# A change to a kernel

A Trainium2 kernel in raw Bass. Each change is traced through the code before it is run; then its result is given, and at the end why.

## The inputs

The reference program's inputs, by name, type and shape:

~~~text
L0_attn_x: float32 [2, 1024, 128]
L0_attn_w_down_q: float32 [64, 128]
L0_attn_w_down_kv: float32 [64, 128]
L0_attn_w_up_q: float32 [1024, 64]
L0_attn_w_up_k: float32 [1024, 64]
L0_attn_w_up_v: float32 [1024, 64]
L0_attn_w_out: float32 [128, 1024]
L0_attn_ln_scale: float32 [128]
L0_attn_ln_bias: float32 [128]
L0_ffn_gate_w: float32 [128, 8]
L0_ffn_gate_b: float32 [8]
L0_ffn_w1: float32 [8, 128, 512]
L0_ffn_b1: float32 [8, 512]
L0_ffn_w2: float32 [8, 512, 128]
L0_ffn_b2: float32 [8, 128]
L0_c: float32 [2, 128]
L0_wmod: float32 [128, 768]
~~~

## The kernel

This version passes the check below. Parts that the changes do not touch are left out, as marked.

~~~python
from contextlib import ExitStack
import numpy as np
import concourse.bass as bass
from concourse import mybir
ALU = mybir.AluOpType
ACT = mybir.ActivationFunctionType
AX = mybir.AxisListType
F32 = mybir.dt.float32
F32R = mybir.dt.float32r
I32 = mybir.dt.int32
P = 128
B, S, D = 2, 1024, 128
H, DH, LAT = 16, 64, 64
NT = B * S // P
TB = S // P
HP = H // 2
NPAIR = B * HP
HALF = 512
NSTEP = 2 * TB
E, F = 8, 512
NSL = TB + E - 1
GS = 3
NG = B * NSL // GS
NA = 4
WROW = 2 * F + F // P + D
EPS = 1e-5
SCALE = 0.125
def ge(eng, sem, value):
    if not (isinstance(value, int) and value <= 0):
        eng.wait_ge(sem, value)
def ge_all(eng, *waits):
    for _, v in waits:
        if not isinstance(v, int):
            eng.compute_val(v)
    for sem, v in waits:
        ge(eng, sem, v)
def build(nc, t, out, dbg=None):
    ctx = ExitStack()
    with ctx:
        def sb(name, shape, dt=F32):
            return ctx.enter_context(nc.sbuf_tensor(name, shape, dt))
        def pb(name, shape=(P, HALF), dt=F32):
            return ctx.enter_context(nc.psum_tensor(name, list(shape), dt))
        def sem(name):
            return ctx.enter_context(nc.semaphore(name))
# ... lines 46 to 70 left out
        us = sb("us", [P, 2, S])
# ... lines 72 to 87 left out
        rd_dram = nc.dram_tensor("rd_dram", [2, 2, HALF], F32, kind="Internal").ap()
        xs_dram = [nc.dram_tensor(f"xs_dram{b}", [NSL * P, D], F32, kind="Internal").ap() for b in range(B)]
        ys_dram = [nc.dram_tensor(f"ys_dram{b}", [NSL * P, D], F32, kind="Internal").ap() for b in range(B)]
        flat = lambda a: a.rearrange("p a n -> p (a n)")
        wuv_sb = us[0:64, 0, :].rearrange("p (h l) -> p h l", h=H)
        wo_sb = flat(vs[0:64, :, :]).rearrange("p (h d) -> p h d", h=H)
# ... lines 94 to 153 left out
        def n_score(p, st, h):
            return 32 * p + 2 * st + h + 1
        def n_add(p, st, h):
            half, kt = divmod(st, TB)
            if last(p):
                return (0 if h else 28 * p) + 7 * half + max(kt, 1)
            return 28 * p + 14 * half + 2 * (max(kt, 1) - 1) + h + 1
        def wait_adds(eng, p, st, heads):
            for h in heads:
                if last(p) and h == 1:
                    eng.wait_ge(s["adx"], n_add(p, st, h))
                elif last(p) or h == heads[-1]:
                    eng.wait_ge(s["add"], n_add(p, st, h))
        def x_use(what, p, k):
            place = {("up", 0): 0, ("up", 1): 1, ("up", 2): 2, ("up", 3): 3, ("den", 1): 4,
                     ("out", 0): 5, ("den", 0): 6, ("out", 1): 7}[what, k]
            at = p - 2 if what == "up" else p if (what, k) == ("den", 0) else p + 1
            if isinstance(at, int):
                if at < 0:
                    return 4 * p + k
                if at == 0:
                    return 4 * 2 + (k if what == "up" else 4)
                if at == NPAIR:
                    return 8 * (NPAIR - 2) + 5 + 8 + {4: 0, 5: 1, 7: 2}[place]
                if at >= NPAIR - 2:
                    return 8 * (NPAIR - 2) + 5 + 4 * (at - NPAIR + 2) + place - 4
            return 8 * at + 5 + place
        def step_before(p, st, n):
            st -= n
            if st < 0:
                p, st = p - 1, st + NSTEP
            return None if isinstance(p, int) and p < 0 else (p, st)
        def pairs(eng, body):
            body(0, 0)
            with eng.Fori(1, NPAIR - 3, 2) as p:
                body(p, 1)
                body(p + 1, 0)
            for q in range(NPAIR - 3, NPAIR):
                body(q, q % 2)
        def is_first(p):
            return isinstance(p, int) and p == 0
        def last(p, n=1):
            return isinstance(p, int) and p >= NPAIR - n
        MAXN = [0, 0, 0, 2] + [3] * 10 + [0] * 2
        UP_STEPS = (1, 2, 3, 4)
        DEN1, OUT0, DEN0, OUT1 = 5, 7, 10, 13
        NACT = 2
        ROPE = []
        for n in range(4):
            ROPE += [(n, 0), (n, 1), (n, 2)]
            if n >= NACT:
                ROPE.append((n, 3))
            if n:
                ROPE.append((n - 1, 4))
        ROPE.append((3, 4))
        NROPE = len(ROPE)
        ROPE_STEPS = {5: 1, 6: 1, 7: 1, 8: 1, 9: 1, 10: 1, 11: 1, 12: 1, 13: 2, 14: 4, 15: 4}
        ACT_ROPE = {8: 0, 11: 1}
        LAST_ADD = 12
        T_H2, T_LG = 6, 8
        T_BANK = [ps_s[0], ps_s[1], ps_m[1], ps_o]
        C_BANK = [ps_s[2], ps_s[3], ps_s[0], ps_s[1]]
        @block.tensor
        def _(pe):
            pe.wait_ge(s["crep"], 1)
            pe.wait_ge(d_mod, 16)
            for b in range(B):
                for n in range(2):
                    nc.tensor.matmul(ps_s[2 * b + n][:, 0:3 * D], c_rep[:, b, :], wmod_sb[:, n * 3 * D:(n + 1) * 3 * D],
                                     start=True, stop=True).then_inc(s["modps"], 1)
            pe.wait_ge(d_vo, 32)
            for n, bank in enumerate((ps_m[1], ps_o)):
                for j in range(4):
                    for h in range(2):
                        head = 2 * (4 * n + j) + h
                        ins = nc.tensor.matmul(bank[64 * h:64 * h + 64, j * P:(j + 1) * P], wuv_sb[:, head, :],
                                               wo_sb[:, head, :], start=True, stop=True)
                ins.then_inc(s["gps"], 1)
            def latents(b):
# ... lines 233 to 239 left out
                for n in range(4 * b, 4 * b + 4):
# ... lines 241 to 243 left out
                    nc.tensor.matmul(C_BANK[n % 4][:], wd_sb[:, w, :], hT[:, b * S + half * HALF:b * S + (half + 1) * HALF],
                                     start=True, stop=True).then_inc(s["cps"], 1)
                ge(pe, s["lev"], b)
                for n in range(TB):
                    k = b * TB + n
                    ins = nc.tensor.matmul(ps_m[0][:, n * LAT:(n + 1) * LAT], hT[:, k * P:(k + 1) * P],
                                           wd_sb[:, 1, 0:LAT], start=True, stop=True)
                ins.then_inc(s["lps"], 1)
            def up(q, j):
                w, half = divmod(j, 2)
                ge(pe, s["xev"], x_use("up", q, j))
                if j == 0:
                    pe.wait_ge(s["wsp"], 2 * (q + 1))
                c = (cq, ck)[w][:, bass.ds((q // HP) * S + half * HALF, HALF)]
                nc.tensor.matmul(ps_x[:], wh[:, w, :], c, start=True, stop=False)
                nc.tensor.matmul(ps_x[:], wl[:, w, :], c, start=False, stop=True).then_inc(s["xps"], 1)
            def maxima(q, par, n):
                h, r = divmod(n, 16)
# ... lines 262 to 266 left out
                nc.tensor.matmul(ps_m[n % 2][:], qs[:, qt, :], kk[:, par, h, kh * HALF:(kh + 1) * HALF],
                                 start=True, stop=True).then_inc(s["maxps"], 1)
            def score(p, par, st, h):
                half, kt = divmod(st, TB)
                if st == 0:
                    pe.wait_ge(d_ql[h], 16 * (p + 1))
                    pe.wait_ge(d_kh[h], 16 * (p + 1))
                before = step_before(p, st, 2)
                if before:
                    ge(pe, s["exp"], n_score(*before, h))
                bank = ps_s[2 * (st % 2) + h]
                nc.tensor.matmul(bank[:], kk[:, par, h, kt * P:(kt + 1) * P], qq[:, par, h, half * HALF:(half + 1) * HALF],
                                 start=True, stop=False)
                if st == 0:
                    pe.wait_ge(d_m[h], 16 * (p + 1))
                nc.tensor.matmul(bank[:], k2[0:65, par, h, kt * P:(kt + 1) * P], q2[0:65, par, h, half * HALF:(half + 1) * HALF],
                                 start=False, stop=True).then_inc(s["scores"], 1)
            def pv(p, par, st):
                half, kt = divmod(st, TB)
# ... lines 286 to 294 left out
            def denominators(p, half):
                ge(pe, s["xev"], x_use("den", p, half))
                wait_adds(pe, p, TB * half + TB - 1, (0, 1))
                for h in range(2):
                    ins = nc.tensor.matmul(ps_x[32 * h:32 * h + 32, :], ones[:, 0:32], acc[:, half, h, :], start=True, stop=True)
                ins.then_inc(s["xps"], 1)
            def outputs(p, half):
                ge(pe, s["xev"], x_use("out", p, half))
                pe.wait_ge(s["mul"], 2 * p + half + 1)
                for n in range(4):
                    ins = nc.tensor.matmul(ps_x[:, n * P:(n + 1) * P], ou[:, half, n * P:(n + 1) * P],
                                           g_all[:, p // HP, p % HP, :], start=True, stop=True)
                ins.then_inc(s["xps"], 1)
            pe.wait_ge(s["init"], 1)
# ... lines 309 to 320 left out
            pe.wait_ge(s["gfold"], 2)
            def h2_features(b):
                pe.wait_ge(s["h2x"], b + 1)
                for g in range(2):
                    for n in range(4):
                        ins = nc.tensor.transpose(ps_m[g][:, n * P:(n + 1) * P], h2[:, TB * b + 4 * g + n, :], ident[:])
                    ins.then_inc(s["h2tp"], 1)
            def logits(b):
                pe.wait_ge(s["h2te"], 2 * b + 2)
                for n in range(TB):
                    ins = nc.tensor.matmul(ps_m[0][:, n * E:(n + 1) * E], h2T[:, n * P:(n + 1) * P], gw_sb[:],
                                           start=True, stop=True)
                ins.then_inc(s["lgp"], 1)
            def counts_before(b):
                pe.wait_ge(s["cnt"], b + 1)
                last_tile = rt[b][:, 9, :].rearrange("p (e t) -> p e t", e=E)[:, :, TB - 1]
                nc.tensor.matmul(ps_m[1][:, 0:E], tri[:], last_tile, start=True, stop=True)
                nc.tensor.matmul(ps_m[1][:, E:2 * E], ones_sq[:], last_tile, start=True, stop=True).then_inc(s["pre"], 1)
            def pair(p, par):
                for st in range(NSTEP):
                    if last(p):
                        if st == 0:
                            pe.wait_ge(s["maxr"], 32 * NPAIR)
                            h2_features(0)
                        if st == 3:
                            logits(0)
                        if st == 10:
                            counts_before(0)
                    todo = [] if last(p) else list(range(sum(MAXN[:st]), sum(MAXN[:st + 1])))
                    score(p, par, st, 0)
                    for n in todo[:1]:
                        maxima(p + 1, 1 - par, n)
                    score(p, par, st, 1)
                    for n in todo[1:2]:
                        maxima(p + 1, 1 - par, n)
                    if st > 0:
                        pv(p, par, st - 1)
                    elif not is_first(p):
                        pv(p - 1, 1 - par, NSTEP - 1)
                    for n in todo[2:]:
                        maxima(p + 1, 1 - par, n)
                    if st in UP_STEPS and not last(p, 2):
                        up(p + 2, st - UP_STEPS[0])
                    if not is_first(p):
                        if st == DEN1:
                            denominators(p - 1, 1)
                        if st == OUT0:
                            outputs(p - 1, 0)
                        if st == OUT1:
                            outputs(p - 1, 1)
                    if st == DEN0:
                        denominators(p, 0)
            pairs(pe, pair)
            pv(NPAIR - 1, 1, NSTEP - 1)
            ge(pe, s["xev"], x_use("den", NPAIR - 1, 1))
            wait_adds(pe, NPAIR - 1, NSTEP - 1, (0, 1))
            for h in range(2):
                ins = nc.tensor.matmul(ps_x[64 * h:64 * h + 64, :], ones[:], acc[:, 1, h, :], start=True, stop=True)
            ins.then_inc(s["xps"], 1)
            def slots_T(i, k):
                g = i // GS
                if i % GS == 0:
                    pe.wait_ge(d_xs[g % 2], 16 * (k // (2 * GS) + 1))
                ge(pe, s["xte"], k)
                nc.tensor.transpose(ps_s[2][:, 0:P], xs[:, g % 2, i % GS, :], ident[:]).then_inc(s["xtp"], 1)
            def up_e(i, k):
                pe.wait_ge(s["xte"], k + 1)
                pe.wait_ge(d_wp[i], 16 * (k // (2 * GS) + 1))
                ge(pe, s["hev"], k - 1)
                for c in range(4):
                    ins = nc.tensor.matmul(ps_s[i % 2][:, c * P:(c + 1) * P], w1_sb[i][:, c * P:(c + 1) * P], xT[i % 2],
                                           start=True, stop=True)
                ins.then_inc(s["hps"], 1)
            def down_e(i, k):
                pe.wait_ge(s["hev"], k + 1)
                ge(pe, s["yev"], k)
                for c in range(4):
                    ins = nc.tensor.matmul(ps_s[3][:, 0:D], hid[i % 2][:, c * P:(c + 1) * P],
                                           w2_sb[i][:, c * P:(c + 1) * P], start=(c == 0), stop=(c == 3))
                ins.then_inc(s["yo"], 1)
            def tiles(k0, begin=False, end=False, between=None):
                for i in range(2 * GS):
                    if i == 0 and begin:
                        slots_T(0, 0)
                    up_e(i, k0 + i)
                    if not (end and i == 2 * GS - 1):
                        slots_T((i + 1) % (2 * GS), k0 + i + 1)
                    if not (begin and i == 0):
                        down_e((i - 1) % (2 * GS), k0 + i - 1)
                    if between and i in between:
                        between[i]()
                if end:
                    down_e(2 * GS - 1, k0 + 2 * GS - 1)
            pe.wait_ge(s["exp"], 32 * NPAIR)
            tiles(0, begin=True, between={0: lambda: outputs(NPAIR - 1, 0), 1: lambda: outputs(NPAIR - 1, 1)})
            tiles(2 * GS, between={T_H2 - 2 * GS: lambda: h2_features(1), T_LG - 2 * GS: lambda: logits(1)})
            counts_before(1)
            with pe.Fori(2, NG // 2 - 1) as g2:
                tiles(g2 * (2 * GS))
            tiles(2 * GS * (NG // 2 - 1), end=True)
        @block.scalar
        def _(act):
            act.wait_ge(d_in, 16)
            nc.scalar.activation(c_e[:, 0, :], c_col[:], ACT.Exp, scale=-1.0).then_inc(s["silu"], 1)
            def root(n):
                b = n % 2
                act.wait_ge(s["rq"], n + 1)
                nc.scalar.activation(sd[:, 1, b * TB:(b + 1) * TB], sd[:, 0, b * TB:(b + 1) * TB], ACT.Sqrt).then_inc(s["rs"], 1)
            root(0)
            root(1)
            for n in range(4):
                act.wait_ge(s["modps"], n + 1)
                dst = mod[:, n // 2, 3 * (n % 2):3 * (n % 2) + 3, :].rearrange("p a d -> p (a d)")
                nc.scalar.copy(dst, ps_s[n][:, 0:3 * D]).then_inc(s["modsb"], 1)
            act.wait_ge(s["nrm"], 1)
            for k in range(TB, NT):
                ins = nc.scalar.activation(h0[:, k, :], x_sb[:, k, :], ACT.Identity, scale=sd[:, 0, k:k + 1],
                                           bias=nmr[:, k - TB:k - TB + 1])
# ... lines 439 to 443 left out
            def features(g):
                if g == 0:
                    act.wait_ge(d_lns, 16)
                act.wait_ge(s["trp"], g + 1)
                nc.scalar.activation(hT[:, g * HALF:(g + 1) * HALF], T_BANK[g][:], ACT.Identity,
                                     bias=lns[:, 1:2], scale=lns[:, 0:1]).then_inc(s["tre"], 1)
            def upper(n):
                half, w = divmod(n % 4, 2)
                c = (n // 4) * S + half * HALF
                act.wait_ge(s["cps"], n + 1)
                nc.scalar.copy((cq, ck)[w][:, c:c + HALF], C_BANK[n % 4][:]).then_inc(s["cev"], 1)
            def values_out(b):
                act.wait_ge(s["lps"], b + 1)
                nc.scalar.copy(c_all[:, TB * b:TB * b + TB, :].rearrange("p a l -> p (a l)"), ps_m[0][:]).then_inc(s["lev"], 1)
            def up_out(q, j):
                w, half = divmod(j, 2)
                act.wait_ge(s["xps"], x_use("up", q, j) + 1)
                if j == 0:
                    ge(act, s["rope"], NROPE * q)
                nc.scalar.copy(us[:, w, half * HALF:(half + 1) * HALF], ps_x[:]).then_inc(s["xev"], 1)
            def upper_rot(q, n):
                w, half = divmod(n, 2)
                act.wait_ge(s["rope"], NROPE * q + ROPE.index((n, 2)) + 1)
                c = slice(half * HALF, (half + 1) * HALF)
                nc.scalar.copy(xh[:, w, c], us[:, w, c]).then_inc(s["xhc"], 1)
# ... lines 469 to 478 left out
            def o_out(p, half):
                act.wait_ge(s["pv"], 16 * p + 8 * half + 8)
                if not is_first(p):
                    act.wait_ge(s["xps"], x_use("out", p - 1, half) + 1)
                nc.scalar.copy(ou[:, half, :], ps_o[:]).then_inc(s["oev"], 1)
            def den_out(p, half):
                act.wait_ge(s["xps"], x_use("den", p, half) + 1)
                ge(act, d_d1, 32 * (2 * p + half))
                nc.scalar.copy(den[:], ps_x[0:64, :]).then_inc(s["xev"], 1)
# ... lines 488 to 507 left out
            for j in range(4):
                up_out(1, j)
            for n in range(NACT):
                upper_rot(1, n)
            def h2T_out(b):
                for g in range(2):
                    act.wait_ge(s["h2tp"], 2 * b + g + 1)
                    nc.scalar.copy(h2T[:, g * HALF:(g + 1) * HALF], ps_m[g][:]).then_inc(s["h2te"], 1)
            def exp_logits(b):
                act.wait_ge(s["lgx"], b + 1)
                nc.scalar.activation(rt[b][:, 1, :], rt[b][:, 0, :], ACT.Exp).then_inc(s["ex2"], 1)
            def pair(p, par):
                for st in range(NSTEP):
                    expo(p, st, 0)
                    expo(p, st, 1)
                    if last(p):
                        if st == 0:
                            h2T_out(0)
                        if st == 5:
                            exp_logits(0)
                    if st == 0 and not is_first(p):
                        o_out(p - 1, 1)
                    if st == 8:
                        o_out(p, 0)
                    if st in UP_STEPS and not last(p, 2):
                        up_out(p + 2, st - UP_STEPS[0])
                    if st == DEN1 and not is_first(p):
                        den_out(p - 1, 1)
                    if st == DEN0:
                        den_out(p, 0)
                    if st in ACT_ROPE and not last(p, 2):
                        upper_rot(p + 2, ACT_ROPE[st])
            pairs(act, pair)
            def hidden(i, k):
                act.wait_ge(s["hps"], k + 1)
                ge(act, s["yo"], k - 1)
                for c in range(4):
                    ins = nc.scalar.activation(hid[i % 2][:, c * P:(c + 1) * P], ps_s[i % 2][:, c * P:(c + 1) * P], ACT.Relu,
                                               bias=b1_sb[i][:, c:c + 1])
                ins.then_inc(s["hev"], 1)
            def slots_out(i, k):
                act.wait_ge(s["xtp"], k + 1)
                ge(act, s["hps"], k - 1)
                nc.scalar.copy(xT[i % 2], ps_s[2][:, 0:P]).then_inc(s["xte"], 1)
            def y_out(i, k):
                act.wait_ge(s["yo"], k + 1)
                ge(act, d_ys[i // GS], 16 * (k // (2 * GS)))
                nc.scalar.copy(ys[:, i // GS, i % GS, :], ps_s[3][:, 0:D]).then_inc(s["yev"], 1)
            slots_out(0, 0)
            for k in range(NA * GS):
                hidden(k % (2 * GS), k)
                if k + 1 < NA * GS:
                    slots_out((k + 1) % (2 * GS), k + 1)
                if k:
                    y_out((k - 1) % (2 * GS), k - 1)
                if k == T_H2:
                    h2T_out(1)
                if k == NA * GS - 1:
                    exp_logits(1)
            y_out((NA * GS - 1) % (2 * GS), NA * GS - 1)
            with act.Fori(NA // 2, NG // 2) as g2:
                for i in range(2 * GS):
                    hidden(i, g2 * (2 * GS) + i)
        @block.gpsimd
        def _(pool):
            V = nc.gpsimd
            V.memset(ident[:], 0.0).then_inc(s["pool"], 1)
            pool.wait_ge(s["pool"], 1)
            V.affine_select(out=ident[:], in_=ident[:], compare_op=ALU.not_equal, fill=1.0, base=0,
                            pattern=[[-1, P]], channel_multiplier=1).then_inc(s["init"], 1)
            V.memset(ones_sq[:], 1.0)
            V.memset(half_neg[:], -0.5)
            V.memset(again[:], 1.0).then_inc(s["pool"], 1)
            V.memset(zero[:], 0.0).then_inc(s["pool"], 1)
            pool.wait_ge(s["pool"], 3)
            V.memset(again[:].rearrange("p (e t) -> p e t", e=E)[:, :, 0:1], 0.0)
            V.affine_select(out=tri[:], in_=ones_sq[:], compare_op=ALU.is_gt, fill=0.0, base=0,
                            pattern=[[1, P]], channel_multiplier=-1)
            V.iota(rev[:], [[-1, E]], base=E, channel_multiplier=0, allow_small_or_imprecise_dtypes=True)
            V.iota(thr[:], [[P, TB]], base=0, channel_multiplier=0, allow_small_or_imprecise_dtypes=True)
            V.iota(tix[:], [[1, NSL]], base=0, channel_multiplier=0,
                   allow_small_or_imprecise_dtypes=True).then_inc(s["init"], 1)
            def split(q):
                pool.wait_ge(d_w, 16 * (q + 1))
# ... lines 592 to 612 left out
            def add(p, st, h):
                half, kt = divmod(st, TB)
                pool.wait_ge(s["exp"], n_score(p, st, h))
                if kt == 1:
                    first = probs[:, (st - 1) % 4, h, :]
                    if not is_first(p):
                        pool.wait_ge(s["xps"], x_use("den", p - 1, half) + 1)
                else:
                    first = acc[:, half, h, :]
                    pool.wait_ge(s["add"], n_add(p, st, h) - (1 if last(p) else 2))
                V.tensor_tensor(acc[:, half, h, :], first, probs[:, st % 4, h, :], ALU.add).then_inc(s["add"], 1)
            def inverse_root(b):
                v = sd[:, 0, b * TB:(b + 1) * TB]
                pool.wait_ge(s["lnq"], b + 1)
                V.tensor_tensor(v, v, half_neg[:], ALU.pow).then_inc(s["lnr"], 1)
            def scatter(b):
                pool.wait_ge(d_zero, 16 * B)
                pool.wait_ge(s["sc"], 2 * b + 1)
                pool.wait_ge(s["xwx"], b + 1)
                for k in range(b * TB, (b + 1) * TB):
                    nc.gpsimd.indirect_dma_start(out=xs_dram[b], out_offset=bass.IndirectOffsetOnAxis(ap=slot[:, k:k + 1], axis=0),
                                                 in_=xw[:, k, :], in_offset=None).then_inc(d_sc, 16)
            pool.wait_ge(s["gfold"], 2)
            def pair(p, par):
                for st in range(NSTEP):
                    if st % TB and not (last(p) and st > LAST_ADD):
                        add(p, st, 0)
                        if not last(p):
                            add(p, st, 1)
                    if last(p, 2) and not last(p) and st == 9:
                        inverse_root(0)
                    if st == TB and not last(p, 3):
                        split(p + 3)
            pairs(pool, pair)
            def add_b2(k):
                i = k % (2 * GS)
                pool.wait_ge(s["yev"], k + 1)
                y = ys[:, i // GS, i % GS, :]
                V.tensor_tensor(y, y, b2_sb[i], ALU.add).then_inc(s["yoe"], 1)
            scatter(0)
            for k in range(NA * GS):
                add_b2(k)
                if k == 2:
                    inverse_root(1)
            scatter(1)
            for b in range(B):
                groups = NG // B * (b + 1)
                for n in range(2):
                    pool.wait_ge(d_ys[n], 16 * ((groups + 1 - n) // 2))
                for k in range(b * TB, (b + 1) * TB):
                    nc.gpsimd.indirect_dma_start(out=yg[:, k, :], out_offset=None, in_=ys_dram[b],
                                                 in_offset=bass.IndirectOffsetOnAxis(ap=slot[:, k:k + 1], axis=0)
                                                 ).then_inc(d_yg[k // 4], 16)
        @block.vector
        def _(dve):
            seq = [0]
            V = nc.vector
            def then(ins):
                seq[0] += 1
                ins.then_inc(s["dve"], 1)
                dve.wait_ge(s["dve"], seq[0])
            V.memset(ones[:], 1.0)
            V.memset(k2[64:65, :, :, :].bitcast(F32), 1.0).then_inc(s["c"], 1)
            def statistics(src, tiles):
                for k in tiles:
                    ins = V.bn_stats(bst[:, k, :], src[:, k, :])
                then(ins)
                for k in tiles:
                    ins = V.bn_aggr(mv[:, k, :], bst[:, k, :])
                then(ins)
                ts = slice(tiles[0], tiles[-1] + 1)
                V.tensor_scalar_add(sd[:, 0, ts], mv[:, ts, 1], EPS).then_inc(s["rq"], 1)
            def inverse(tiles, n):
                ts = slice(tiles[0], tiles[-1] + 1)
                dve.wait_ge(s["rs"], n)
                then(V.reciprocal(sd[:, 0, ts], sd[:, 1, ts]))
            def normalise(dst, src, tiles):
                for k in tiles:
                    ins = V.tensor_scalar(dst[:, k, :], src[:, k, :], mv[:, k, 0:1], sd[:, 0, k:k + 1],
                                          ALU.subtract, ALU.mult)
                    if dst is hn:
                        ins.then_inc(s["nxt"], 1)
                return ins
            def bias(tiles):
                ts = slice(tiles[0], tiles[-1] + 1)
                V.scalar_tensor_tensor(out=nmr[:], in0=mv[:, ts, 0], scalar=-1.0, in1=sd[:, 0, ts],
                                       op0=ALU.mult, op1=ALU.mult).then_inc(s["nrm"], 1)
# ... lines 700 to 736 left out
            def lower(n):
                half, w = divmod(n % 4, 2)
                c = slice((n // 4) * S + half * HALF, (n // 4) * S + (half + 1) * HALF)
                dst = (cq, ck)[w][64:128, c]
                dve.wait_ge(s["cev"], n + 1)
                V.tensor_tensor(dst, C_BANK[n % 4][64:128, :], dst.bitcast(F32), ALU.subtract).then_inc(s["csub"], 1)
# ... lines 743 to 746 left out
            def rope(q, n, step):
                w, half = divmod(n, 2)
                c = slice(half * HALF, (half + 1) * HALF)
                before = lambda i: dve.wait_ge(s["rope"], NROPE * q + ROPE.index((n, i)) + 1)
                if step == 0:
                    if half == 0:
# ... lines 753 to 769 left out
            def reduce_max(q, n):
                h, r = divmod(n, 16)
                qt, kh = divmod(r, 2)
                dve.wait_ge(s["maxps"], 32 * q + n + 1)
                if r == 0:
                    ge(dve, s["nm"], 2 * q + h - 1)
                V.reduce_max(mx[:, h, kh, qt:qt + 1], ps_m[n % 2][:], AX.X).then_inc(s["maxr"], 1)
            def neg_max(q, h):
                dve.wait_ge(s["maxr"], 32 * q + 16 * (h + 1))
                ge(dve, d_m[h], 16 * q)
                V.tensor_reduce(nm[:, h, :], mx[:, h, :, :].rearrange("p k t -> p t k"), AX.X, ALU.max,
                                negate=True).then_inc(s["nm"], 1)
            def recip(p, half):
                dve.wait_ge(d_d1, 32 * (2 * p + half + 1))
                V.reciprocal(rc[:, half, :, :], denc[:, half, :, :]).then_inc(s["rcp"], 1)
            def divide(p, half):
                dve.wait_ge(d_d3, 32 * (2 * p + half + 1))
                dve.wait_ge(s["oev"], 2 * p + half + 1)
                V.tensor_tensor(ou[:, half, :], ou[:, half, :], rr[:, half, :], ALU.mult).then_inc(s["mul"], 1)
            def out_add(p, half):
                dve.wait_ge(s["xps"], x_use("out", p, half) + 1)
                xt = x_sb[:, bass.ds((p // HP) * TB + 4 * half, 4), :]
                V.tensor_tensor(xt, xt, ps_x[:].rearrange("p (t d) -> p t d", d=D), ALU.add).then_inc(s["xev"], 1)
# ... lines 793 to 811 left out
            def add_sums(st, h):
                half, kt = divmod(st, TB)
                sums = s["adx" if h else "add"]
                dve.wait_ge(s["exp"], n_score(NPAIR - 1, st, h))
                if kt == 1:
                    first = probs[:, (st - 1) % 4, h, :]
                    dve.wait_ge(s["xps"], x_use("den", NPAIR - 2, half) + 1)
                else:
                    first = acc[:, half, h, :]
                    dve.wait_ge(sums, n_add(NPAIR - 1, st, h) - 1)
                V.tensor_tensor(acc[:, half, h, :], first, probs[:, st % 4, h, :], ALU.add).then_inc(sums, 1)
            def block_norm(b):
                tiles, ts = range(b * TB, (b + 1) * TB), slice(b * TB, (b + 1) * TB)
# ... lines 825 to 831 left out
            def block_out(b):
                ts = slice(b * TB, (b + 1) * TB)
                wide = lambda m: mod[:, b, m:m + 1, :].to_broadcast([P, TB, D])
                dve.wait_ge(s["lnr"], b + 1)
                for k in range(b * TB, (b + 1) * TB):
                    ins = V.tensor_scalar(h2[:, k, :], x_sb[:, k, :], mv[:, k, 0:1], sd[:, 0, k:k + 1],
                                          ALU.subtract, ALU.mult)
                then(ins)
                then(V.tensor_tensor(h2[:, ts, :], h2[:, ts, :], wide(4), ALU.mult))
                V.tensor_tensor(h2[:, ts, :], h2[:, ts, :], wide(3), ALU.add).then_inc(s["h2x"], 1)
                dve.wait_ge(s["h2x"], b + 1)
            tok = lambda a: a.unsqueeze(2).to_broadcast([P, TB, E])
            row = lambda a: a.unsqueeze(1).to_broadcast([P, TB, E])
            by_tok = lambda a: a.rearrange("p (t e) -> p t e", e=E)
            by_exp = lambda a: a.rearrange("p (e t) -> p e t", e=E)
            def judge(b):
                r = [by_tok(rt[b][:, n, :]) for n in range(8)]
                dve.wait_ge(s["lgp"], b + 1)
                if b == 0:
                    dve.wait_ge(d_gw, 32)
                    dve.wait_ge(s["init"], 2)
                then(V.tensor_tensor(r[2], by_tok(ps_m[0][:, 0:TB * E]), row(gb_sb[:]), ALU.add))
                then(V.reduce_max(rs[:, 0, :], r[2], AX.X))
                V.tensor_tensor(r[0], r[2], tok(rs[:, 0, :]), ALU.subtract).then_inc(s["lgx"], 1)
            def choose(b):
                r = [by_tok(rt[b][:, n, :]) for n in range(8)]
                dve.wait_ge(s["ex2"], b + 1)
                then(V.reduce_sum(rs[:, 1, :], r[1], AX.X))
                then(V.reciprocal(rs[:, 2, :], rs[:, 1, :]))
                then(V.tensor_tensor(r[3], r[1], tok(rs[:, 2, :]), ALU.mult))
                then(V.reduce_max(rs[:, 3, :], r[3], AX.X))
                then(V.tensor_tensor(r[4], r[3], tok(rs[:, 3, :]), ALU.is_equal))
                then(V.tensor_tensor(r[4], r[4], row(rev[:]), ALU.mult))
                then(V.reduce_max(rs[:, 4, :], r[4], AX.X))
                then(V.tensor_tensor(r[5], r[4], tok(rs[:, 4, :]), ALU.is_equal))
                then(V.scalar_tensor_tensor(out=r[6], in0=r[5], scalar=-2.0, in1=r[3], op0=ALU.mult, op1=ALU.add))
                then(V.reduce_max(rs[:, 5, :], r[6], AX.X))
                then(V.tensor_tensor(r[7], r[6], tok(rs[:, 5, :]), ALU.is_equal))
                then(V.tensor_tensor(r[7], r[7], row(rev[:]), ALU.mult))
                then(V.reduce_max(rs[:, 6, :], r[7], AX.X))
                then(V.tensor_tensor(rs[:, 7, :], rs[:, 6, :], rs[:, 4, :], ALU.is_lt))
                then(V.scalar_tensor_tensor(out=rs[:, 7, :], in0=rs[:, 5, :], scalar=0.0, in1=rs[:, 7, :],
                                            op0=ALU.is_gt, op1=ALU.mult))
                V.tensor_tensor(rs[:, 5, :], rs[:, 5, :], rs[:, 7, :], ALU.mult)
                V.tensor_tensor(rs[:, 6, :], rs[:, 6, :], rs[:, 7, :], ALU.mult)
                then(V.tensor_scalar(rs[:, 8, :], rs[:, 7, :], -1.0, 1.0, ALU.mult, ALU.add))
                V.tensor_tensor(rs[:, 9, :], rs[:, 3, :], rs[:, 8, :], ALU.mult)
                then(V.tensor_tensor(rs[:, 4, :], rs[:, 4, :], rs[:, 8, :], ALU.mult))
                V.tensor_tensor(rs[:, 10, :], rs[:, 9, :], rs[:, 5, :], ALU.add)
                then(V.tensor_tensor(rs[:, 11, :], rs[:, 4, :], rs[:, 6, :], ALU.add))
                one_hot, count = rt[b][:, 8, :], rt[b][:, 9, :]
                then(V.tensor_tensor(by_exp(one_hot), rev[:].unsqueeze(2).to_broadcast([P, E, TB]),
                                     rs[:, 11, :].unsqueeze(1).to_broadcast([P, E, TB]), ALU.is_equal))
                V.tensor_tensor_scan(count, again[:], one_hot, 0.0, ALU.mult, ALU.add).then_inc(s["cnt"], 1)
                dve.wait_ge(s["cnt"], b + 1)
            def scaled(b):
                for k in range(b * TB, (b + 1) * TB):
                    ins = V.tensor_scalar(xw[:, k, :], h2[:, k, :], rs[:, 10, k - b * TB:k - b * TB + 1], None, ALU.mult)
                ins.then_inc(s["xwx"], 1)
            def find_slots(b):
                one_hot, count, at = rt[b][:, 8, :], rt[b][:, 9, :], rt[b][:, 10, :]
                dve.wait_ge(s["pre"], b + 1)
                then(V.tensor_copy(cn[:, 0:2, :].rearrange("p a e -> p (a e)"), ps_m[1][:, 0:2 * E]))
                then(V.tensor_tensor(cmp3[:, :, 0:TB], cn[:, 1, :].unsqueeze(2).to_broadcast([P, E, TB]),
                                     thr[:].unsqueeze(1).to_broadcast([P, E, TB]), ALU.is_gt))
                then(V.reduce_sum(cn[:, 2, :], cmp3[:, :, 0:TB], AX.X))
                then(V.tensor_tensor_scan(cn[:, 3, :], ones_sq[:, 0:E], cn[:, 2, :], 0.0, ALU.mult, ALU.add))
                then(V.tensor_tensor(cn[:, 4, :], cn[:, 3, :], cn[:, 2, :], ALU.subtract))
                then(V.scalar_tensor_tensor(out=cn[:, 5, :], in0=cn[:, 4, :], scalar=float(P), in1=cn[:, 0, :],
                                            op0=ALU.mult, op1=ALU.add))
                then(V.tensor_tensor(by_exp(at), by_exp(count), cn[:, 5, :].unsqueeze(2).to_broadcast([P, E, TB]), ALU.add))
                then(V.tensor_tensor(at, at, one_hot, ALU.mult))
                then(V.reduce_sum(rs[:, 0, :], at.rearrange("p (e t) -> p t e", e=E), AX.X))
                V.tensor_scalar_add(slot[:, b * TB:(b + 1) * TB], rs[:, 0, :], -1.0).then_inc(s["sc"], 1)
                then(V.tensor_tensor(cmp3[:], cn[:, 3, :].unsqueeze(2).to_broadcast([P, E, NSL]),
                                     tix[:].unsqueeze(1).to_broadcast([P, E, NSL]), ALU.is_le))
                then(V.reduce_sum(tcount[:], cmp3[:].rearrange("p e t -> p t e"), AX.X))
                V.tensor_scalar(eid[:, b * NSL:(b + 1) * NSL], tcount[:], float(E - 1), None, ALU.min).then_inc(s["sc"], 1)
                dve.wait_ge(s["sc"], 2 * b + 2)
            def pair(p, par):
                rest = [] if last(p, 2) else list(ROPE)
                for st in range(NSTEP):
                    pieces = ROPE_STEPS.get(st, 0)
                    if last(p) and st % TB:
                        add_sums(st, 1)
                        if st > LAST_ADD:
                            add_sums(st, 0)
                    if last(p, 2) and not last(p):
                        if st == 7:
                            block_norm(0)
                        if st == 14:
                            block_out(0)
                    if last(p):
                        if st == 5:
                            judge(0)
                        if st == 7:
                            choose(0)
                        if st == 9:
                            scaled(0)
                        if st == 11:
                            find_slots(0)
                    if not is_first(p):
                        if st == 1:
                            divide(p - 1, 0)
                        if st == 8:
                            recip(p - 1, 1)
                        if st == 11:
                            divide(p - 1, 1)
                    if not last(p):
                        for n in range(sum(MAXN[:st]), sum(MAXN[:st + 1])):
                            reduce_max(p + 1, n)
                            if n % 16 == 15:
                                neg_max(p + 1, n // 16)
                            if rest and pieces:
                                rope(p + 2, *rest.pop(0))
                                pieces -= 1
                    for _ in range(pieces):
                        if rest:
# ... lines 950 to 959 left out
            pairs(dve, pair)
            p = NPAIR - 1
            divide(p, 0)
            dve.wait_ge(s["xps"], x_use("den", p, 1) + 1)
            V.reciprocal(rr[:, 1, :], ps_x[:]).then_inc(s["xev"], 1)
            dve.wait_ge(s["xev"], x_use("den", p, 1) + 1)
            dve.wait_ge(s["pv"], 16 * NPAIR)
            V.tensor_tensor(ou[:, 1, :], ps_o[:], rr[:, 1, :], ALU.mult).then_inc(s["mul"], 1)
            out_add(p, 0)
            out_add(p, 1)
            dve.wait_ge(s["xev"], x_use("out", p, 1) + 1)
            block_norm(1)
            block_out(1)
            judge(1)
            choose(1)
            find_slots(1)
            scaled(1)
            def slots_out(i, k):
                dve.wait_ge(s["xtp"], k + 1)
                dve.wait_ge(s["hps"], k - 1)
                V.tensor_copy(xT[i % 2], ps_s[2][:, 0:P]).then_inc(s["xte"], 1)
            def y_out(i, k):
                dve.wait_ge(s["yo"], k + 1)
                dve.wait_ge(d_ys[i // GS], 16 * (k // (2 * GS)))
                V.tensor_tensor(ys[:, i // GS, i % GS, :], ps_s[3][:, 0:D], b2_sb[i], ALU.add).then_inc(s["yev"], 1)
            slots_out(0, NA * GS)
            with dve.Fori(NA // 2, NG // 2 - 1) as g2:
                for i in range(2 * GS):
                    slots_out((i + 1) % (2 * GS), g2 * (2 * GS) + i + 1)
                    y_out(i, g2 * (2 * GS) + i)
            for i in range(2 * GS):
                k = (NG // 2 - 1) * 2 * GS + i
                if i < 2 * GS - 1:
                    slots_out(i + 1, k + 1)
                y_out(i, k)
            for g in range(4):
                b = g // 2
                ts = slice(4 * g, 4 * g + 4)
                dve.wait_ge(d_yg[g], 16 * 4)
                then(V.tensor_tensor(yg[:, ts, :], yg[:, ts, :], mod[:, b, 5:6, :].to_broadcast([P, 4, D]), ALU.mult))
                V.tensor_tensor(x_sb[:, ts, :], x_sb[:, ts, :], yg[:, ts, :], ALU.add).then_inc(s["fin"], 1)
        @block.sync
        def _(sp):
            sp.dma_start(c_col[:], t["c_t"]).then_inc(d_in, 16)
            for g in range(4):
                sp.dma_start(x_sb[:, 4 * g:4 * g + 4, :],
                             t["x"][4 * g * P:4 * (g + 1) * P, :].rearrange("(t p) d -> p t d", p=P)).then_inc(d_x[g // 2], 16)
                if g == 1:
                    sp.dma_start(wmod_sb[:], t["wmod"]).then_inc(d_mod, 16)
            sp.dma_start(wuv_sb, t["wuv"]).then_inc(d_vo, 16)
            sp.dma_start(wo_sb, t["wo"]).then_inc(d_vo, 16)
            sp.dma_start(lns[:], t["lns"]).then_inc(d_lns, 16)
            sp.dma_start(wd_sb[:], t["wd"]).then_inc(d_wd, 16)
            def weights(q):
                if isinstance(q, int):
                    ge(sp, s["wsp"], 2 * q)
                    sp.dma_start(wu[:], t["wqk"][q % HP]).then_inc(d_w, 16)
# ... lines 1017 to 1021 left out
            def values(q, par):
                ge_all(sp,
                       (s["pv"], 16 * (q - 1)),
                       (s["lev"], 2))
                b = q // HP
                sp.dma_start(cv[:, par, :, :], c_all[:, bass.ds(b * TB, TB), :]).then_inc(d_cv, 16)
# ... lines 1028 to 1048 left out
            def place_k(q, par):
                for h in range(2):
                    sp.dma_start(k2[0:64, par, h, :].bitcast(F32), xh[64 * h:64 * h + 64, 1, :].bitcast(F32)).then_inc(d_kh[h], 16)
            def max_row(q, par, h):
                ge_all(sp,
                       (s["nm"], 2 * q + h + 1),
                       (s["scores"], 32 * (q - 1)))
                sp.dma_start(q2[64:65, par, h, :].bitcast(F32), nm[:, h, :].bitcast(F32)).then_inc(d_m[h], 16)
            def den_cols(p, half):
                sp.wait_ge(s["xev"], x_use("den", p, half) + 1)
                for h in range(2):
                    sp.dma_start(denc[:, half, h, :], den[32 * h:32 * h + 1, :]).then_inc(d_d1, 16)
            def inv_rows(p, half):
                sp.wait_ge(s["rcp"], 2 * p + half + 1)
                sp.dma_start(rd_dram[half].rearrange("h (p f) -> p h f", f=4), rc[:, half, :, :]).then_inc(d_d2, 16)
            def inv_spread(p, half):
                sp.wait_ge(d_d2, 16 * (2 * p + half + 1))
                for h in range(2):
                    sp.dma_start(rr[64 * h:64 * h + 64, half, :],
                                 rd_dram[half, h:h + 1, :].to_broadcast([64, HALF])).then_inc(d_d3, 16)
# ... lines 1069 to 1114 left out
            def expert_data(g, par, i):
                k = g * GS + i
                by_pool = isinstance(g, int) and g - 2 < NA
                if isinstance(g, int):
                    if k == 2:
                        sp.wait_ge(s["pv"], 16 * NPAIR)
                        wait_adds(sp, NPAIR - 1, NSTEP - 1, (0, 1))
                    if k == 5:
                        sp.wait_ge(s["xps"], x_use("out", NPAIR - 1, 1) + 1)
                ge_all(sp,
                       (s["yoe" if by_pool else "yev"], k - 2 * GS + 1),
# ... lines 1126 to 1128 left out
            def rows(dram, g):
                b = 0 if isinstance(g, int) and g < NG // B else 1
                return dram[b][bass.ds((g - b * (NG // B)) * (GS * P), GS * P), :].rearrange("(t p) d -> p t d", p=P)
            def slots_in(g, par):
                ge_all(sp,
                       (s["xtp"], GS * (g - 1)),
                       (d_sc, 16 * TB * (g // (NG // B) + 1)),
                       (s["sc"], 2))
                sp.dma_start(xs[:, par, :, :], rows(xs_dram, g)).then_inc(d_xs[par], 16)
            def store(g, par):
                if isinstance(g, int) and g < NA:
                    sp.wait_ge(s["yoe"], GS * (g + 1))
                else:
                    ge_all(sp, (s["yev"], GS * (g + 1)), (s["sc"], 4))
                sp.dma_start(rows(ys_dram, g), ys[:, par, :, :]).then_inc(d_ys[par], 16)
            def group(g, par, first=False):
                expert_data(g, par, 0)
                slots_in(g, par)
                expert_data(g, par, 1)
                expert_data(g, par, 2)
                if not first:
                    store(g - 2, par)
            sp.wait_ge(s["sc"], 2)
            for g in range(NA + 4):
                if g == NG // B:
                    sp.wait_ge(s["sc"], 4)
                group(g, g % 2, g < 2)
            with sp.Fori(NA // 2 + 2, NG // 2) as g2:
                group(g2 * 2, 0)
                group(g2 * 2 + 1, 1)
            store(NG - 2, 0)
            store(NG - 1, 1)
            for g in range(4):
                sp.wait_ge(s["fin"], g + 1)
                sp.dma_start(out[4 * g * P:4 * (g + 1) * P, :].rearrange("(t p) d -> p t d", p=P),
                             x_sb[:, 4 * g:4 * g + 4, :]).then_inc(d_out, 16)
            sp.wait_ge(d_out, 64)
def tables():
    inv_freq = 1.0 / 10000.0 ** (np.arange(0, DH, 2, dtype=np.float32) / DH)
    freqs = np.outer(np.arange(S, dtype=np.float32), inv_freq)
    cos = np.concatenate([np.cos(freqs), np.cos(freqs)], -1)[:, ::2].T
    sin = np.concatenate([np.sin(freqs), np.sin(freqs)], -1)[:, ::2].T
    return (np.ascontiguousarray(np.concatenate([cos] * 4), dtype=np.float32),
            np.ascontiguousarray(np.concatenate([-sin, sin] * 2), dtype=np.float32))
def layout(i):
    def up(w):
        w = np.asarray(w).reshape(HP, 2, DH // 2, 2, LAT).transpose(0, 4, 1, 3, 2).reshape(HP, LAT, 2 * DH)
        return np.concatenate([w, w], 1)
    cos, sin = tables()
    f = lambda a: np.ascontiguousarray(np.asarray(a))
    return {
        "x": f(i["L0_attn_x"]).reshape(B * S, D),
# ... lines 1181 to 1190 left out
        "experts": f(np.concatenate([np.asarray(i["L0_ffn_w1"]),
                                     np.asarray(i["L0_ffn_w2"]).reshape(E, 4, P, D).transpose(0, 2, 1, 3).reshape(E, P, 4 * D),
                                     np.asarray(i["L0_ffn_b1"]).reshape(E, 4, P).transpose(0, 2, 1),
                                     np.broadcast_to(np.asarray(i["L0_ffn_b2"])[:, None, :], (E, P, D))], 2)),
    }
def kernel(**inputs):
    import concourse.bacc as bacc
    from concourse.bass_utils import run_bass_kernel_spmd
    nc = bacc.Bacc("TRN2", target_bir_lowering=False, num_devices=1)
    arrays = layout(inputs)
    aps = {n: nc.dram_tensor(f"in_{n}", a.shape, mybir.dt.from_np(a.dtype), kind="ExternalInput").ap()
           for n, a in arrays.items()}
    out = nc.dram_tensor("out_dram", [B * S, D], F32, kind="ExternalOutput").ap()
# ... lines 1204 to 1207 left out
~~~

## The check

Each version is built for the chip and then run in the instruction-level simulator with its race detector on. The run must end, and the outputs must be finite and agree with the reference within bounds. A version can fail by a data race, a semaphore race, a deadlock, NaN or inf, wrong values, a read of memory that it has not written, or a refusal by the build. The simulator fills memory that was never written with NaN and refuses most reads of bytes that still belong to an earlier tile.

## Change 1, to the kernel above

~~~diff
--- before.py
+++ after.py
@@ -21,7 +21,7 @@
 NSL = TB + E - 1
 GS = 3
 NG = B * NSL // GS
-NA = 4
+NA = NG // B
 WROW = 2 * F + F // P + D
 EPS = 1e-5
 SCALE = 0.125
@@ -209,8 +209,8 @@
         NROPE = len(ROPE)
         ROPE_STEPS = {5: 1, 6: 1, 7: 1, 8: 1, 9: 1, 10: 1, 11: 1, 12: 1, 13: 2, 14: 4, 15: 4}
         ACT_ROPE = {8: 0, 11: 1}
-        LAST_ADD = 12
-        T_H2, T_LG = 6, 8
+        LAST_ADD = 10
+        T_H2, T_LG, T_CN = 6, 7, 11
         T_BANK = [ps_s[0], ps_s[1], ps_m[1], ps_o]
         C_BANK = [ps_s[2], ps_s[3], ps_s[0], ps_s[1]]
         @block.tensor
@@ -342,9 +342,9 @@
                         if st == 0:
                             pe.wait_ge(s["maxr"], 32 * NPAIR)
                             h2_features(0)
-                        if st == 3:
+                        if st == 2:
                             logits(0)
-                        if st == 10:
+                        if st == 8:
                             counts_before(0)
                     todo = [] if last(p) else list(range(sum(MAXN[:st]), sum(MAXN[:st + 1])))
                     score(p, par, st, 0)
@@ -398,26 +398,25 @@
                     ins = nc.tensor.matmul(ps_s[3][:, 0:D], hid[i % 2][:, c * P:(c + 1) * P],
                                            w2_sb[i][:, c * P:(c + 1) * P], start=(c == 0), stop=(c == 3))
                 ins.then_inc(s["yo"], 1)
-            def tiles(k0, begin=False, end=False, between=None):
+            def tiles(k0, lead=True, follow=True, between={}):
+                if lead:
+                    slots_T(0, k0)
                 for i in range(2 * GS):
-                    if i == 0 and begin:
-                        slots_T(0, 0)
                     up_e(i, k0 + i)
-                    if not (end and i == 2 * GS - 1):
+                    if i < 2 * GS - 1 or follow:
                         slots_T((i + 1) % (2 * GS), k0 + i + 1)
-                    if not (begin and i == 0):
+                    if i or not isinstance(k0, int) or k0:
                         down_e((i - 1) % (2 * GS), k0 + i - 1)
-                    if between and i in between:
+                    if i in between:
                         between[i]()
-                if end:
-                    down_e(2 * GS - 1, k0 + 2 * GS - 1)
             pe.wait_ge(s["exp"], 32 * NPAIR)
-            tiles(0, begin=True, between={0: lambda: outputs(NPAIR - 1, 0), 1: lambda: outputs(NPAIR - 1, 1)})
-            tiles(2 * GS, between={T_H2 - 2 * GS: lambda: h2_features(1), T_LG - 2 * GS: lambda: logits(1)})
-            counts_before(1)
-            with pe.Fori(2, NG // 2 - 1) as g2:
-                tiles(g2 * (2 * GS))
-            tiles(2 * GS * (NG // 2 - 1), end=True)
+            tiles(0, between={0: lambda: outputs(NPAIR - 1, 0), 1: lambda: outputs(NPAIR - 1, 1)})
+            tiles(2 * GS, lead=False, between={T_H2 - 2 * GS: lambda: h2_features(1), T_LG - 2 * GS: lambda: logits(1),
+                                               T_CN - 2 * GS: lambda: counts_before(1)})
+            tiles(4 * GS, lead=False, follow=False)
+            with pe.Fori(3, NG // 2) as g2:
+                tiles(g2 * (2 * GS), follow=False)
+            down_e(2 * GS - 1, NG * GS - 1)
         @block.scalar
         def _(act):
             act.wait_ge(d_in, 16)
@@ -523,7 +522,7 @@
                     if last(p):
                         if st == 0:
                             h2T_out(0)
-                        if st == 5:
+                        if st == 3:
                             exp_logits(0)
                     if st == 0 and not is_first(p):
                         o_out(p - 1, 1)
@@ -555,17 +554,20 @@
                 nc.scalar.copy(ys[:, i // GS, i % GS, :], ps_s[3][:, 0:D]).then_inc(s["yev"], 1)
             slots_out(0, 0)
             for k in range(NA * GS):
-                hidden(k % (2 * GS), k)
                 if k + 1 < NA * GS:
                     slots_out((k + 1) % (2 * GS), k + 1)
+                hidden(k % (2 * GS), k)
                 if k:
                     y_out((k - 1) % (2 * GS), k - 1)
                 if k == T_H2:
                     h2T_out(1)
-                if k == NA * GS - 1:
+                if k == T_LG + 1:
                     exp_logits(1)
-            y_out((NA * GS - 1) % (2 * GS), NA * GS - 1)
-            with act.Fori(NA // 2, NG // 2) as g2:
+            for k in range(NA * GS, 6 * GS):
+                hidden(k % (2 * GS), k)
+                if k == NA * GS:
+                    y_out((k - 1) % (2 * GS), k - 1)
+            with act.Fori(3, NG // 2) as g2:
                 for i in range(2 * GS):
                     hidden(i, g2 * (2 * GS) + i)
         @block.gpsimd
@@ -654,7 +656,8 @@
                 add_b2(k)
                 if k == 2:
                     inverse_root(1)
-            scatter(1)
+                if k == T_CN:
+                    scatter(1)
             for b in range(B):
                 groups = NG // B * (b + 1)
                 for n in range(2):
@@ -922,13 +925,13 @@
                         if st == 14:
                             block_out(0)
                     if last(p):
+                        if st == 3:
+                            judge(0)
                         if st == 5:
-                            judge(0)
+                            choose(0)
                         if st == 7:
-                            choose(0)
+                            scaled(0)
                         if st == 9:
-                            scaled(0)
-                        if st == 11:
                             find_slots(0)
                     if not is_first(p):
                         if st == 1:
@@ -982,16 +985,17 @@
                 dve.wait_ge(s["yo"], k + 1)
                 dve.wait_ge(d_ys[i // GS], 16 * (k // (2 * GS)))
                 V.tensor_tensor(ys[:, i // GS, i % GS, :], ps_s[3][:, 0:D], b2_sb[i], ALU.add).then_inc(s["yev"], 1)
-            slots_out(0, NA * GS)
-            with dve.Fori(NA // 2, NG // 2 - 1) as g2:
-                for i in range(2 * GS):
-                    slots_out((i + 1) % (2 * GS), g2 * (2 * GS) + i + 1)
-                    y_out(i, g2 * (2 * GS) + i)
-            for i in range(2 * GS):
-                k = (NG // 2 - 1) * 2 * GS + i
-                if i < 2 * GS - 1:
-                    slots_out(i + 1, k + 1)
-                y_out(i, k)
+            def tiles(k0, first, i0=0):
+                slots_out(i0, k0 + i0)
+                for i in range(i0, 2 * GS):
+                    if i < 2 * GS - 1:
+                        slots_out(i + 1, k0 + i + 1)
+                    if i > i0 or not first:
+                        y_out((i - 1) % (2 * GS), k0 + i - 1)
+            tiles(4 * GS, True, GS)
+            with dve.Fori(3, NG // 2) as g2:
+                tiles(g2 * (2 * GS), False)
+            y_out(2 * GS - 1, NG * GS - 1)
             for g in range(4):
                 b = g // 2
                 ts = slice(4 * g, 4 * g + 4)
@@ -1149,13 +1153,10 @@
                 if not first:
                     store(g - 2, par)
             sp.wait_ge(s["sc"], 2)
-            for g in range(NA + 4):
+            for g in range(NG):
                 if g == NG // B:
                     sp.wait_ge(s["sc"], 4)
                 group(g, g % 2, g < 2)
-            with sp.Fori(NA // 2 + 2, NG // 2) as g2:
-                group(g2 * 2, 0)
-                group(g2 * 2 + 1, 1)
             store(NG - 2, 0)
             store(NG - 1, 1)
             for g in range(4):
~~~

### Trace

1. The hunks in order.
 - `NA = NG // B`: 4 becomes 5 (NSL=15, NG=10), so the ACT/Pool share is tiles 0..14.
 - `LAST_ADD` 12→10 touches `acc`, `add`. `T_LG` 8→7, new `T_CN`=11.
 - PE last pair: `logits(0)` moves to st 2 (ps_m[0]), `counts_before(0)` to st 8 (ps_m[1]).
 - PE `tiles` is rewritten (ps_s[0..3]; `xtp`, `hps`, `yo`), and `counts_before(1)` goes inside.
 - ACT: `exp_logits(0)` at st 3; `slots_out` before `hidden`; a tail for k=15..17; loop from 3.
 - Pool: `scatter(1)` after `add_b2(11)`.
 - DVE: judge/choose/scaled/find_slots at st 3/5/7/9; new `tiles`.
 - SP: all ten groups unrolled.

2. `LAST_ADD`=10. Pool adds head 0 for st 9 and 10; st 10 has kt=2 and brings `add` to 28·15+9. DVE `add_sums(11, 0)` waits `n_add - 1` = 28·15+7+3-1 = 28·15+9. Can two engines' increments mix? DVE's first increment follows Pool's last one, so the count stays ordered. At st 12..15 DVE waits on its own counts. Closed.

3. Last pair, batch 0. PE `h2_features(0)` at st 0; ACT `h2T_out(0)` at st 0 gives `h2te`=2; PE `logits(0)` at st 2 waits for 2. DVE at st 3 first waits exp of (15,3,1), then `lgp`. ACT issues both expos of st 3 before `exp_logits(0)`, so DVE can reach judge and give `lgx`. No cycle.
 DVE `choose(0)` at st 5 needs exp(5,1) and `ex2`, both available. PE at st 8 waits `cnt`≥1 before score(8); choose needs no score past st 5. `find_slots(0)` at st 9 needs exp(9,1) and `pre`; PE gives `pre` at st 8. `recip(p-1,1)` at DVE st 8 needs the PE denominators of st 5. Closed.
 ps_m[0] is read by judge while PE next writes ps_m[1]. The earlier reader of ps_m[1] is ACT, ended by `h2te`≥2 before logits. No bank conflict.
 Does moving `scaled(0)` to st 7 overwrite a live alias of `xw`? Its allocation is left out, so no fault can be read there. At that point exp of (15,7,1) orders all PE work up to score(15,7,1).

4. PE tile sequence. `tiles(0)`: T0, up0, T1; up1, T2, down0; ... up5, T6, down4. The condition `i or not isinstance(k0, int) or k0` is false only at k=0. `tiles(6, lead=False)`: up6, T7, down5, h2; up7, T8, down6, logits; ... up11, T12, down10, counts. `tiles(12)`: up12, T13, down11; ... up17, down16 with no T18. The loop has g2=3,4: T18, up18, T19, down17; ... ; T24, up24, T25, down23; ... up29, down28. The final call is down29. Each tile appears once.

5. ACT order. Iteration k does slots_out(k+1), hidden(k), y_out(k-1). Could the new order lock? slots_out(k+1) needs T(k+1), which follows up(k); up(k) needs `hev`≥k-1 and `xte`≥k+1, met by iteration k-1. T(k+1) needs `xte`≥k+1 too. Down(k-1) needs `hev`≥k, given by hidden(k-1), and `yev`≥k-1, given by y_out(k-2). All are earlier in ACT order. The xT overwrite waits `hps`≥k, so up(k-1) has finished reading that half. Closed.
 k=6: h2T_out(1) waits for features after down5; down5 needs hidden(5), already done. `h2x`=2 needs `lnr`=2 from Pool after add_b2(2), unaffected. k=8: slots_out(9) needs T9 after up8, then exp_logits(1) needs judge(1), fed by logits at k=7. DVE choose(1) then gives `cnt`=2 for PE after down10. ps_m[1] is rewritten only after `h2te`≥4. Closed.

6. Handover at 15. ACT's slots_out covers up to 14; y_out(14) comes after hidden(15). DVE `tiles(12, True, 3)`: slots_out(3,15), slots_out(4,16), slots_out(5,17), y_out(3,15), y_out(4,16). Loop at 18: slots_out 18, 19, y_out(5,17). The last is y_out(5,29).
 Can `xte` be raised by either engine at once? DVE's 15 waits `xtp`≥16, and T15 waits `xte`≥15, so ACT is finished. `yev`: DVE's 15 waits `yo`≥16, and down15 waits `yev`≥15, after ACT's y_out(14). The same chains separate their PSUM reads of ps_s[2] and ps_s[3].
 hidden(15) needs up15, which needs DVE's slots_out(15); down14 comes after T16, whose wait `xte`≥16 is then met. ACT's y_out(14) is therefore reachable.

7. The new wait value at the loop entry: y_out(5, k0-1) waits `16 * (k // (2 * GS))`, at g2=3 17//6=2 → 32, at g2=4 23//6=3 → 48. Tile 17 is group 5 and overwrites group 3's rows; `d_ys[1]`=32 means groups 1 and 3 are stored. Tile 23 is group 7, and 48 includes group 5. Right in both trips.

8. Pool and SP. Scatter(1) needs `sc`≥3 and `xwx`≥2, from DVE after counts at k=11. Add_b2(11) needs down11, which needs T13 and group 4's data. Group 4 is issued before SP's `sc`≥4 wait at g=5; its waits are `yoe`≥7,8,9, `xtp`≥9 and `d_sc`≥128. Store(2) in group 4 gives `d_ys[0]`=32 for y_out(12). No cycle.
 May scatter(1)'s increments satisfy group 4's `d_sc`≥128? Scatter(1) follows tile 11's output, after T12's wait on group 4's load, so that wait has passed. Group 5 waits 256: all 16 scatters. PE's T15 waits for it without holding back tile 11. The Trainium skill's DMA page requires the full completion count before a dependent transfer, and these waits use full counts.
 Group 5: `yoe`≥10,11,12, store(3) `yoe`≥12. Group 6: `by_pool` is 4<5, `yoe`≥13,14,15; store(4) needs 15, exactly Pool's total. Group 7 uses `yev`≥16,17,18; y_out(17) runs after slots_out(19), which needs only group 6. Group 8: `yev`≥19,20,21, `xtp`≥21; store(6) 21. Group 9: `yev`≥22..24, with y_out(23) needing T25 and group 8 only. The last stores need 27 and 30.

9. Unrolling SP makes every g an integer. `rows` picks batch 1 for g≥5 with offset g-5, at most 4·384 rows, ending at 1920 = NSL·P. The k==2 and k==5 waits stay in group 0 and group 1. The eid loads in `expert_data` are left out; eid columns 15..29 are written before `sc`=4, which SP awaits at g=5. The final gathers wait 48 and 32 for batch 0 (groups 0,2,4 and 1,3), then 80 and 80.

10. No cycle, missing wait or mixed count was found. The riskiest new access is DVE taking over xT and `xte` at tile 15, closed by T15's `ge(pe, s["xte"], k)` with `dve.wait_ge(s["xtp"], k + 1)`. The remaining risk is in aliases of left-out buffers used two steps earlier. The forecast is a pass.

Verdict before the run: it passes the check (chance of passing: 84 in 100).

### Result

The version passed the check.

## Why change 1 passed

A near version failed with a data race:

~~~text
RaceCondition: Single-core race (core 0)
WRITE(us) without proper synchronization with prior op WRITE(us) that updates d_wp0 to 80, but this WRITE only waited on d_wp0 >= 64. Both are SDMA packets (numbered per (queue, engine) ring, over the whole run, in the order their producers registered them): prior is packets on HWDGE queue of SP (qSPDynamicHW) engines 0,1,2,3,4,5,6,7,8,9,10,11,12,13,14,15 (#593 on engine 0); current is packets on HWDGE queue of SP (qSPDynamicHW) engines 0,1,2,3,4,5,6,7,8,9,10,11,12,13,14,15 (#598 on engine 0): same ring (engine 0), but no packet from #593 up to (not including) #598 carries DMB or WB, and a bit [cut]
[cut]
~~~

From that version to this one:

~~~diff
--- before.py
+++ after.py
@@ -1154,11 +1154,8 @@
                     store(g - 2, par)
             sp.wait_ge(s["sc"], 2)
-            for g in range(NA + 4):
+            for g in range(NG):
                 if g == NG // B:
                     sp.wait_ge(s["sc"], 4)
                 group(g, g % 2, g < 2)
-            with sp.Fori(NA // 2 + 2, NG // 2) as g2:
-                group(g2 * 2, 0)
-                group(g2 * 2 + 1, 1)
             store(NG - 2, 0)
             store(NG - 1, 1)
~~~

The easiest place to break was the SP group sequence, because it was written in terms of `NA`. With `NA = NG // B` = 5, the near version's `for g in range(NA + 4)` issues groups 0 to 8, and `sp.Fori(NA // 2 + 2, NG // 2)` then runs once with g2=4 and issues groups 8 and 9. Group 8 goes out twice. Expert slot 0 is loaded by groups 0, 2, 4, 6 and 8, so its fifth load raises `d_wp0` to 80. The repeated load writes the same bytes of `us` with the same group-number waits, which only cover the four earlier loads (`d_wp0` >= 64). That is the pair in the message: #593 raising the semaphore to 80, then #598 on the same ring. The repeat identification follows from the loop bounds; the load line in `expert_data` and the alias on `us` are left out.

Here `for g in range(NG):` issues each of groups 0 to 9 once, followed by `store(NG - 2, 0)` and `store(NG - 1, 1)`. The waits of each group on `yoe` or `yev` then separate it from the tiles of group g-2. The deciding rule is in the message and in the Trainium skill's DMA page: two DMAs on one ring are not ordered in their writes by the ring; a wait on the first one's full completion count orders them.

The trace in hindsight. The forecast was right. Steps 8 and 9 decided it: they walk SP's groups 4 to 9, one trip each, with waits `yoe` 7 to 15 and then `yev` 16 to 24, and stores ending at 27 and 30. The trace did not state that the old bounds would issue group 8 twice once `NA` is 5, though it counted the new sequence correctly. Step 3's doubt about `xw` and step 10's about left-out aliases rested on unprinted allocations; the pass settles them for the simulator only. Step 9's remark on the loads in `expert_data` also rested on left-out lines. The chip was not run.

To carry over. When a constant that sets the bounds of both an unrolled loop and a following hardware loop changes, list the indices each one issues and check that every group appears exactly once, because a repeated DMA carries waits that do not cover its own first copy.
